# A change to a kernel

A Trainium2 kernel in raw Bass. Each change is traced through the code before it is run; then its result is given, and at the end why.

## The inputs

The reference program's inputs, by name, type and shape:

~~~text
x: float32 [8, 256, 256]
ctx_1024: float32 [8, 256, 256]
fside_Bx1xSxS2_0: float32 [8, 1, 256, 256]
L0_attn_in_proj_w: float32 [256, 1288]
L0_attn_conv_weight: float32 [768, 1, 4]
L0_attn_conv_bias: float32 [768]
L0_attn_dt_bias: float32 [8]
L0_attn_A_log: float32 [8]
L0_attn_D_param: float32 [8]
L0_attn_norm_weight: float32 [512]
L0_attn_out_proj_w: float32 [512, 256]
L0_xattn_Wq: float32 [1024, 256]
L0_xattn_Wk: float32 [1024, 256]
L0_xattn_Wv: float32 [1024, 256]
L0_xattn_Wo: float32 [256, 1024]
L0_ffn_g1: float32 [256]
L0_ffn_g2: float32 [256]
L0_ffn_wq: float32 [256, 256]
L0_ffn_wk: float32 [256, 64]
L0_ffn_wv: float32 [256, 64]
L0_ffn_wo: float32 [256, 256]
L0_ffn_gate: float32 [256, 4]
L0_ffn_w1: float32 [4, 256, 768]
L0_ffn_w2: float32 [4, 768, 256]
L0_ffn_w3: float32 [4, 256, 768]
~~~

## The kernel

This version passes the check below. Parts that the changes do not touch are left out, as marked.

~~~python
from contextlib import ExitStack
import numpy as np
import concourse.bass as bass
from concourse import mybir
F32 = mybir.dt.float32
I32 = mybir.dt.int32
FR = mybir.dt.float32r
ALU = mybir.AluOpType
ACT = mybir.ActivationFunctionType
AX_X = mybir.AxisListType.X
P = 128
B, S, D = 8, 256, 256
KD = D // P
TOK = B * S
GT = 4
NG = TOK // (P * GT)
GN = GT * P
QT = S // P
DI, NST, NH, HD, TAPS = 512, 128, 8, 64, 4
# ... lines 20 to 24 left out
XI = XH * XD
ET = XI // P
VW = XD + 1
AH, AKV, AD = 16, 4, 16
REP = AH // AKV
AQKV = (AH + 2 * AKV) * AD
AVW = AD + 1
RMS_EPS = 1.1920928955078125e-07
NE, HID = 4, 3 * D
HT = HID // P
NEG = -1e30
C_ID, C_UPTO, C_AFTER, C_CAUSAL, C_ROW, C_LOW = 0, 128, 256, 384, 640, 644
# ... lines 37 to 53 left out
def semaphores(nc, ctx, stage, names):
    return {n: ctx.enter_context(nc.semaphore(f"{stage}_{n}")) for n in names.split()}
# ... lines 56 to 58 left out
def split_matmul(pe, out, a, b, start, stop):
    (ah, al), (bh, bl) = a, b
    pe.matmul(out, ah, bl, start=start, stop=False)
    pe.matmul(out, al, bh, start=False, stop=False)
    return pe.matmul(out, ah, bh, start=False, stop=stop)
# ... lines 64 to 78 left out
def inverse_root(dve, ch, out, var, eps, tmp):
    ch.link(dve.tensor_scalar(tmp[1], var, eps, None, ALU.add))
    inverse_root_of(dve, ch, out, tmp)
# ... lines 82 to 89 left out
        ch.link(dve.scalar_tensor_tensor(out=out, in0=t, scalar=1.5, in1=out, op0=ALU.add, op1=ALU.mult))
# ... lines 91 to 98 left out
def transposes_in(pe, src, ident, banks, tiles, ready, done):
    for t in range(GT):
        pe.wait_ge(ready, t + 1)
        for k in range(tiles):
            ins = pe.transpose(banks[k][:, t * P:(t + 1) * P], src[:, t, k * P:(k + 1) * P], ident)
            if t == GT - 1:
                ins.then_inc(done, 1)
def part_high(act, out, psum, scale=None):
    if scale is None:
        return act.activation(out, psum, ACT.Copy)
    return act.activation(out, psum, ACT.Identity, scale=scale)
def part_low(dve, out, psum, high, scale=None):
    return dve.scalar_tensor_tensor(out=out, in0=psum, scalar=1.0 if scale is None else scale,
                                    in1=high.bitcast(F32), op0=ALU.mult, op1=ALU.subtract)
def load_weights(nc, ctx, I, W, K, XN, ps, stored):
# ... lines 114 to 118 left out
    with ExitStack() as own:
        st, mv, rstd, nt = (own.enter_context(nc.sbuf_tensor(f"w_{n}", shape, F32)) for n, shape in
                            (("st", [P, GT, 6]), ("mv", [P, GT, 2]), ("rstd", [P, GT]), ("nt", [P, 2, GT])))
        xn = own.enter_context(nc.sbuf_tensor("w_xn", [P, GT, D], F32))
# ... lines 123 to 159 left out
                    pool.tensor_tensor(W[n][1][:], raw[n][:], W[n][0][:].bitcast(F32), ALU.subtract).then_inc(s["low"], 1)
# ... lines 161 to 180 left out
                dve.tensor_tensor(W[n][1][:], raw[n][:], W[n][0][:].bitcast(F32), ALU.subtract).then_inc(s["low"], 1)
# ... lines 182 to 187 left out
def stage_mamba(nc, ctx, g, I, W, K, XN, XG, CX, ps, s, last):
    with ExitStack() as own:
        def sb(name, shape, dt=F32):
            return own.enter_context(nc.sbuf_tensor("a_" + name, shape, dt))
        y = sb("y", [P, GT, DI])
        st, nt = sb("st", [P, GT, 6]), sb("nt", [P, 2, GT])
        uh, ul = K["uh"], K["ul"]
# ... lines 195 to 207 left out
        ss, rs = sb("ss", [P, GT]), sb("rs", [P, GT])
        yh, yl = sb("yh", [P, GT, XT, P], FR), sb("yl", [P, GT, XT, P], FR)
        T, J, DB, YO, SM = ps[0:2], ps[2:4], ps[4:6], ps[6], ps[7]
        ZB = (YO, DB[1], T[1], DB[0])
        ident = K["const"][:, C_ID:C_ID + P]
        upto, after = K["const"][:, C_UPTO:C_UPTO + P], K["const"][:, C_AFTER:C_AFTER + P]
# ... lines 214 to 233 left out
        def _(pe):
# ... lines 235 to 289 left out
                pe.sem_inc(s["D"], 1)
# ... lines 291 to 311 left out
            def project(t):
                pe.wait_ge(s["yl"], t + 1)
                if t >= 2:
                    pe.wait_ge(s["res"], t - 1)
                for k in range(XT):
                    ins = split_matmul(pe, DB[t % 2][:, 0:D], (yh[:, t, k, :], yl[:, t, k, :]),
                                       [w[:, k, :] for w in W["wout"]], k == 0, k == XT - 1)
                ins.then_inc(s["O"], 1)
# ... lines 320 to 331 left out
        def _(act):
            act.wait_ge(s["dtp"], 1)
            act.activation(dtf, SM[0:NH, :], ACT.Copy).then_inc(s["dtf"], 1)
            for n in range(CT + 1):
                if n < CT:
# ... lines 337 to 340 left out
                    act.activation(cv[:, n % 2, :], J[n % 2][:], ACT.Identity, bias=K["tapb"][:, f:f + 1],
                                   scale=K["taps"][:, f, TAPS - 1:TAPS]).then_inc(s["cv"], 1)
# ... lines 343 to 355 left out
            def squares(t):
                act.wait_ge(s["yg"], t + 1)
                if t:
                    act.wait_ge(s["ss"], t)
                act.activation(sq, y[:, t, :], ACT.Square, accum_out=ss[:, t:t + 1]).then_inc(s["ss"], 1)
# ... lines 361 to 375 left out
        def _(dve):
            ch = Chain(dve, s["chain"])
            def convolve(n):
# ... lines 379 to 381 left out
                src = J[n % 2][:].rearrange("p (b l) -> p b l", b=2)
# ... lines 383 to 391 left out
            def activate(n):
                dve.wait_ge(s["th"], n + 1)
                dve.wait_ge(s["conv"], n + 1)
                dve.scalar_tensor_tensor(out=xs[:, ORDER[n], :], in0=th[:, n % 2, :], scalar=1.0, in1=cv[:, n % 2, :],
                                         op0=ALU.add, op1=ALU.mult).then_inc(s["xs"], 1)
# ... lines 397 to 401 left out
            dve.scalar_tensor_tensor(out=e[:], in0=r[:], scalar=-2.0, in1=v[:], op0=ALU.mult,
                                     op1=ALU.add).then_inc(s["nv"], 1)
# ... lines 404 to 425 left out
            def gates():
                for t in range(GT):
                    dve.wait_ge(s["zt"], t + 1)
                    dve.scalar_tensor_tensor(out=zg[:, t, :], in0=zg[:, t, :], scalar=1.0, in1=ZB[t][:],
                                             op0=ALU.add, op1=ALU.mult).then_inc(s["zg"], 1)
            def front(t):
# ... lines 432 to 441 left out
                dve.tensor_tensor(heads(xd[:, t % 2, :]), heads(T[t % 2][:]), wide(dt[:, t, :]), ALU.mult).then_inc(s["dx"], 1)
                dve.tensor_tensor(heads(y[:, t, :]), heads(T[t % 2][:]), wide(K["dpar"][:]), ALU.mult).then_inc(s["xd"], 1)
# ... lines 444 to 454 left out
            def mid(t):
                dve.wait_ge(s["Y"], t + 1)
                dve.wait_ge(s["xd"], t + 1)
                dve.tensor_tensor(y[:, t, :], y[:, t, :], J[t % 2][:], ALU.add).then_inc(s["y"], 1)
# ... lines 459 to 466 left out
            def low(t):
                dve.wait_ge(s["yh"], t + 1)
                part_low(dve, yl[:, t].rearrange("p k n -> p (k n)"), T[t % 2][:],
                         yh[:, t].rearrange("p k n -> p (k n)")).then_inc(s["yl"], 1)
            for i in range(GT + 1):
                if i < GT:
                    if i == 0:
                        gates()
                        dve.wait_ge(last["stored"], 48)
                    dve.wait_ge(s["xT"], i + 1)
# ... lines 477 to 483 left out
            dve.wait_ge(s["ss"], GT)
            inverse_root(dve, ch, rs[:], ss[:], 4 * DI * SSM_EPS, (nt[:, 0], nt[:, 1]))
            for t in range(GT):
                dve.wait_ge(s["O"], t + 1)
                dve.scalar_tensor_tensor(out=XG[:, t, :], in0=DB[t % 2][:, 0:D], scalar=rs[:, t:t + 1],
                                         in1=XN[:, t, :], op0=ALU.mult, op1=ALU.add).then_inc(s["res"], 1)
# ... lines 490 to 492 left out
def stage_cross(nc, ctx, g, W, K, XG, CX, ps, s, last):
    with ExitStack() as own:
        def sb(name, shape, dt=F32):
            return own.enter_context(nc.sbuf_tensor("b_" + name, shape, dt))
        st, rstd, nt = sb("st", [P, GT, 6]), sb("rstd", [P, GT]), sb("nt", [P, 2, GT])
        mv = K["moments"]
        xn = sb("xn", [P, GT, D])
        uh, ul = K["uh"], K["ul"]
# ... lines 501 to 510 left out
        ot = sb("ot", [P, GT, XI])
        PJ, S3, T2, O2 = ps[0], ps[1:4], ps[4:6], ps[6:8]
        ident = K["const"][:, C_ID:C_ID + P]
        NU = ET * 2
        NHD = 2 * NU
# ... lines 516 to 523 left out
        def _(pool):
            pool.memset(va[:, :, :, XD], 1.0).then_inc(s["ones"], 1)
        @block.tensor
        def _(pe):
            pe.wait_ge(s["cl"], 1)
            for n in range(NV):
                t, half = n // 2, n % 2
                bank = (PJ, *S3)[n % 4]
# ... lines 532 to 538 left out
            pe.wait_ge(s["ul"], KD)
            def project(j, which):
                n = 2 * j + which
                if n:
                    pe.wait_ge(s["qk"], n)
                else:
                    pe.wait_ge(s["va"], NV // 2)
                    pe.wait_ge(s["v"], NV // 2)
                w, x = (W["wq"], (uh, ul)) if which == 0 else (W["wk"], c)
                for k in range(KD):
                    ins = split_matmul(pe, PJ[:], [a[:, k, j * P:(j + 1) * P] for a in w],
                                       [a[:, k, :] for a in x], k == 0, k == KD - 1)
                ins.then_inc(s["QK"], 1)
            def scores(n):
# ... lines 553 to 556 left out
                if n >= 3:
                    pe.wait_ge(s["sm"], 2 * (n - 2))
# ... lines 559 to 562 left out
                ins.then_inc(s["S"], 1)
            def turn(n):
                pe.wait_ge(s["ex"], 2 * (n + 1))
# ... lines 566 to 571 left out
                ins.then_inc(s["T"], 1)
            def values(n):
# ... lines 574 to 583 left out
                ins.then_inc(s["PV"], 1)
            project(0, 0)
            project(0, 1)
            pe.wait_ge(s["ones"], 1)
# ... lines 588 to 602 left out
            def turn_heads(t, i):
                if t:
                    pe.wait_ge(s["ol"], 2 * t - 1 + i)
# ... lines 606 to 608 left out
                ins.then_inc(s["oT"], 1)
            def project_out(t, i):
                pe.wait_ge(s["ol"], 2 * t + i + 1)
# ... lines 612 to 616 left out
                ins.then_inc(s["R"], 1)
# ... lines 618 to 625 left out
        def _(act):
            act.activation(eh[:].rearrange("p (k n) -> p k n", k=KD), cr[:], ACT.Copy).then_inc(s["ch"], 1)
            for n in range(0, NV, 2):
                t, half, bank = n // 2, n % 2, (PJ, *S3)[n % 4]
                act.wait_ge(s["V"], n + 1)
                act.activation(va[:, t, half * 8:half * 8 + 8, 0:XD], bank[:].rearrange("p (h d) -> p h d", h=8),
                               ACT.Copy).then_inc(s["va"], 1)
            for k in range(KD):
                act.wait_ge(s["xnT"], k + 1)
                part_high(act, uh[:, k, :], T2[k][:]).then_inc(s["uh"], 1)
            def place(n):
                j, which = n // 2, n % 2
                act.wait_ge(s["QK"], n + 1)
                if j >= 2:
                    act.wait_ge(s["S"], 4 * (j - 1))
                act.activation((q, k_)[which][:, j % 2, :], PJ[:], ACT.Copy).then_inc(s["qk"], 1)
            place(0)
            place(1)
            for n in range(NHD):
                for qt in range(QT):
                    act.wait_ge(s["sm"], 2 * n + qt + 1)
                    act.activation(pp[:, n % 3, qt, :], pp[:, n % 3, qt, :], ACT.Exp, bias=nm[:, n % 4, qt:qt + 1],
                                   scale=-1.0).then_inc(s["ex"], 1)
                if n % 4 < 2 and n // 4 + 1 < ET:
                    place(2 * (n // 4 + 1) + n % 4)
            for t in range(GT):
                for i in range(2):
                    act.wait_ge(s["oT"], 2 * t + i + 1)
                    if t:
                        act.wait_ge(s["R"], 2 * t - 1 + i)
                    act.activation(o[0][:, 4 * i:4 * i + 4, :], T2[i][:].rearrange("p (k n) -> p k n", k=4),
                                   ACT.Copy).then_inc(s["oh"], 1)
        @block.vector
        def _(dve):
            ch = Chain(dve, s["chain"])
            inverse_root(dve, ch, rstd[:], mv[:, :, 1], LN_EPS, (nt[:, 0], nt[:, 1]))
            for t in range(GT):
                dve.tensor_scalar(xn[:, t, :], XG[:, t, :], mv[:, t, 0:1], rstd[:, t:t + 1],
                                  ALU.subtract, ALU.mult).then_inc(s["xn"], 1)
            dve.wait_ge(s["ch"], 1)
            dve.tensor_tensor(c[1], cr[:], c[0].bitcast(F32), ALU.subtract).then_inc(s["cl"], 1)
            for n in range(NV):
                if n % 2:
                    t, half, bank = n // 2, n % 2, (PJ, *S3)[n % 4]
                    dve.wait_ge(s["V"], n + 1)
                    dve.tensor_copy(va[:, t, half * 8:half * 8 + 8, 0:XD],
                                    bank[:].rearrange("p (h d) -> p h d", h=8)).then_inc(s["v"], 1)
            for k in range(KD):
                dve.wait_ge(s["uh"], k + 1)
                part_low(dve, ul[:, k, :], T2[k][:], uh[:, k, :]).then_inc(s["ul"], 1)
            def masked(n):
                b = n // 2 % 2
                dve.wait_ge(s["S"], n + 1)
                if n >= 3:
                    dve.wait_ge(s["T"], n - 2)
                for qt in range(QT):
                    dve.tensor_tensor_reduce(out=pp[:, n % 3, qt, :], in0=S3[n % 3][:, qt * S:(qt + 1) * S],
                                             in1=mask[:, b * QT + qt, :], scale=-1.0, scalar=3e38, op0=ALU.add,
                                             op1=ALU.min, accum_out=nm[:, n % 4, qt:qt + 1]).then_inc(s["sm"], 1)
            def place(n):
                dve.wait_ge(s["T"], n + 1)
                if n >= 2:
                    dve.wait_ge(s["PV"], n - 1)
                dve.tensor_copy(pt[:, n % 2, :], T2[n % 2][:]).then_inc(s["pt"], 1)
            def normalise(u):
                j, b = u // 2, u % 2
                dve.wait_ge(s["PV"], 2 * u + 2)
                src = O2[u % 2][:, 0:4 * VW].rearrange("p (h q d) -> p h q d", h=2, q=QT)
# ... lines 694 to 707 left out
            def add(t):
                dve.wait_ge(s["R"], 2 * t + 2)
                dve.tensor_tensor(XG[:, t, :], XG[:, t, :], O2[t % 2][:, 0:D], ALU.add).then_inc(s["res"], 1)
                dve.wait_ge(s["res"], t + 1)
                moments(dve, ch, XG[:, t, :], st[:, t, :], mv[:, t, :])
            for t in range(GT):
                for i in range(2):
                    dve.wait_ge(s["oh"], 2 * t + i + 1)
                    part_low(dve, o[1][:, 4 * i:4 * i + 4, :], T2[i][:].rearrange("p (k n) -> p k n", k=4),
                             o[0][:, 4 * i:4 * i + 4, :]).then_inc(s["ol"], 1)
# ... lines 718 to 721 left out
def stage_attention(nc, ctx, g, I, W, K, XN, XG, scratch, ps, s, last):
    with ExitStack() as own:
        def sb(name, shape, dt=F32):
            return own.enter_context(nc.sbuf_tensor("c_" + name, shape, dt))
        parts = sb("parts", [P, 2 * KD * GN], FR)
        qs = parts[:].rearrange("p (t g c d) -> p t g c d", t=GT, g=AKV, c=2)
        oh, ol = (x.rearrange("p (k n) -> p k n", k=KD) for x in (parts[:, 0:KD * GN], parts[:, KD * GN:2 * KD * GN]))
        st, mvn, rstn = sb("st", [P, GT, 6]), sb("mvn", [P, GT, 2]), sb("rstn", [P, GT])
        nt, nt2, roots = sb("nt", [P, 2, GT]), sb("nt2", [P, 2, 2, GT]), sb("roots", [P, 2, GT])
        rstd, scale = roots[:, 0], roots[:, 1]
        mv = K["moments"]
        ln = sb("ln", [P, GT, D])
        xr = sb("xr", [P, GT, D])
        sq, ss, rs = sb("sq", [P, D]), sb("ss", [P, GT]), sb("rs", [P, GT])
        uh, ul = K["uh"], K["ul"]
        NR, HALF = AH + AKV, AD // 2
        ra, rb = sb("ra", [P, 2, NR * AD]), sb("rb", [P, 2, NR * AD])
        rot = sb("rot", [P, 2, NR * AD])
        ks = sb("ks", [P, GT, AKV, 2, AD], FR)
        v = sb("v", [P, GT, AKV, AVW])
        qv = sb("qv", [P, 2, REP, GN], FR)
        kv = sb("kv", [P, 2, 2, GN], FR)
        qb = rot[:].rearrange("p a b -> p (a b)")[:, 0:GN]
        kT = sb("kT", [P, GN], FR)
        repeat = sb("repeat", [P, 2 * AKV, 2 * REP, AD], FR)
        NB = 3
        pp = sb("pp", [P, 4, NB * P])
        nm = sb("nm", [P, 4, QT])
        pt = sb("pt", [P, 4, NB * P])
        rc = sb("rc", [P, 2, 2 * QT])
        ot = sb("ot", [P, GT, AH * AD])
# ... lines 753 to 762 stand in the diff
        def _(sp):
            sp.dma_start(XN[:], I["x"][(g + 1) % NG]).then_inc(s["next_x"], 16)
# ... lines 765 to 771 stand in the diff
        def _(pool):
            pool.memset(v[:, :, :, AD], 1.0).then_inc(s["ones"], 1)
            pool.tensor_copy(repeat[:], identr.bitcast(F32).rearrange("p (a d) -> p a d", d=AD).unsqueeze(2)
                             .to_broadcast([P, 2 * AKV, 2 * REP, AD])).then_inc(s["repeat"], 1)
            for t in range(GT):
                pool.wait_ge(s["qkh"], 2 * t + 2)
                q = rot[:, t % 2, 0:AH * AD].rearrange("p (g d) -> p g d", g=AKV)
                k = rot[:, t % 2, AH * AD:NR * AD].rearrange("p (g d) -> p g d", g=AKV)
                pool.tensor_tensor(qs[:, t, :, 1, :], q, qs[:, t, :, 0, :].bitcast(F32), ALU.subtract).then_inc(s["qkl"], 1)
                pool.tensor_tensor(ks[:, t, :, 1, :], k, ks[:, t, :, 0, :].bitcast(F32), ALU.subtract).then_inc(s["qkl"], 1)
            for m in range(AKV):
                pool.wait_ge(s["built"], 3 * m + 1)
# ... lines 784 to 790 stand in the diff
            transposes_in(pe, xr, ident, TB, KD, s["xr"], s["xT"])
            pe.wait_ge(s["ul"], KD)
            for t in range(GT):
                for k in range(KD):
                    ins = split_matmul(pe, ps[t][:, 0:AQKV], (uh[:, k, t * P:(t + 1) * P], ul[:, k, t * P:(t + 1) * P]),
                                       [w[:, k, :] for w in W["aqkv"]], k == 0, k == KD - 1)
                ins.then_inc(s["QKV"], 1)
# ... lines 798 to 818 stand in the diff
                    at, w = (b * QT + qt) * P, (qt + 1) * P
                    for part in range(2):
                        ins = pe.matmul(SB[n % 3][:, qt * P:qt * P + w], qv[:, m % 2, r, at:at + P],
                                        kv[:, m % 2, part, b * S:b * S + w], start=part == 0, stop=part == 1)
                ins.then_inc(s["S"], 1)
            def turn(n):
                pe.wait_ge(s["ex"], 2 * (n + 1))
                if n >= 2:
                    pe.wait_ge((s["pta"], s["ptv"])[n % 2], n // 2)
                for i in range(NB):
                    ins = pe.transpose(TB[n % 2][:, i * P:(i + 1) * P], pp[:, n % 4, i * P:(i + 1) * P], ident)
                ins.then_inc(s["T"], 1)
            def values(n):
                u, hp = n // 2, n % 2
                b = where(n)[1]
                pe.wait_ge((s["pta"], s["ptv"])[n % 2], n // 2 + 1)
                if hp == 0 and u >= 2:
                    pe.wait_ge(s["o"], u - 1)
                for qt, i, kt in ((0, 0, 0), (1, 1, 0), (1, 2, 1)):
                    at = (hp * QT + qt) * AKV * AVW
                    ins = pe.matmul(OB[u % 2][:, at:at + AKV * AVW], pt[:, n % 4, i * P:(i + 1) * P],
                                    v[:, b * QT + kt].rearrange("p a b -> p (a b)"), start=kt == 0, stop=kt == qt)
                ins.then_inc(s["PV"], 1)
# ... lines 842 to 847 stand in the diff
            for i in range(3):
                build(i)
            scores(0)
            scores(1)
            for n in range(NHD + 1):
                if n + 2 < NHD:
                    scores(n + 2)
                if n < NHD:
                    turn(n)
                if n >= 1:
                    values(n - 1)
                if n % PER in (0, 2, 4) and n // PER + 1 < AKV:
                    build(3 * (n // PER + 1) + n % PER // 2)
                if n in NEXT:
                    k = NEXT.index(n)
                    if k == 0:
                        pe.wait_ge(s["built"], 3 * AKV)
                        pe.wait_ge(s["xn"], GT)
                    else:
                        pe.wait_ge(s["nl"], k)
# ... lines 868 to 882 stand in the diff
                act.wait_ge(s["xT"], k + 1)
                part_high(act, uh[:, k, :], TB[k][:], K["g1"][:, k:k + 1]).then_inc(s["uh"], 1)
            for t in range(GT):
                act.wait_ge(s["rot"], t + 1)
                q = rot[:, t % 2, 0:AH * AD].rearrange("p (g d) -> p g d", g=AKV)
                k = rot[:, t % 2, AH * AD:NR * AD].rearrange("p (g d) -> p g d", g=AKV)
                act.activation(qs[:, t, :, 0, :], q, ACT.Copy).then_inc(s["qkh"], 1)
# ... lines 890 to 904 stand in the diff
            for i in range(3):
                built(i)
            for n in range(NHD + 1):
                if n < NHD:
                    act.wait_ge(s["sm"], 2 * n + 1)
                    act.activation(pp[:, n % 4, 0:P], pp[:, n % 4, 0:P], ACT.Exp, bias=nm[:, n % 4, 0:1],
                                   scale=-1.0).then_inc(s["ex"], 1)
                    act.wait_ge(s["sm"], 2 * n + 2)
                    act.activation(pp[:, n % 4, P:NB * P], pp[:, n % 4, P:NB * P], ACT.Exp, bias=nm[:, n % 4, 1:2],
                                   scale=-1.0).then_inc(s["ex"], 1)
                if n >= 1 and n % 2:
                    place = n - 1
                    act.wait_ge(s["T"], place + 1)
                    if place >= 4:
                        act.wait_ge(s["PV"], place - 3)
                    act.activation(pt[:, place % 4, :], TB[place % 2][:, 0:NB * P], ACT.Copy).then_inc(s["pta"], 1)
                if n % PER in (1, 3, 5) and n // PER + 1 < AKV:
                    built(3 * (n // PER + 1) + n % PER // 2)
                if n - 2 in NEXT:
# ... lines 924 to 940 stand in the diff
            tmp = (nt[:, 0], nt[:, 1])
            ch.link(dve.tensor_scalar(nt2[:, 1, 0], mv[:, :, 1], LN_EPS, None, ALU.add))
            ch.link(dve.scalar_tensor_tensor(out=nt2[:, 1, 1], in0=nt2[:, 1, 0], scalar=RMS_EPS, in1=mv[:, :, 1],
                                             op0=ALU.mult, op1=ALU.add))
            inverse_root_of(dve, ch, roots[:], (nt2[:, 0], nt2[:, 1]))
            for t in range(GT):
                dve.tensor_scalar(xr[:, t, :], XG[:, t, :], mv[:, t, 0:1], scale[:, t:t + 1],
                                  ALU.subtract, ALU.mult).then_inc(s["xr"], 1)
            for t in range(GT):
                dve.tensor_scalar(ln[:, t, :], XG[:, t, :], mv[:, t, 0:1], rstd[:, t:t + 1],
                                  ALU.subtract, ALU.mult).then_inc(s["ln"], 1)
            for k in range(KD):
                dve.wait_ge(s["uh"], k + 1)
                part_low(dve, ul[:, k, :], TB[k][:], uh[:, k, :], K["g1"][:, k:k + 1]).then_inc(s["ul"], 1)
            def halves(ap):
                return ap.rearrange("p (h c d) -> p h c d", c=2, d=HALF)
            def table(t, i):
                return K["rope"][:, t % QT, i, :].unsqueeze(1).to_broadcast([P, NR, HALF])
            for t in range(GT):
                dve.wait_ge(s["QKV"], t + 1)
                src, a, b = halves(ps[t][:, 0:NR * AD]), halves(ra[:, t % 2]), halves(rb[:, t % 2])
                if t >= 2:
                    dve.wait_ge(s["rot"], t - 1)
                ch.then(dve.tensor_tensor(a, src, K["rope"][:, t % QT, 0, :].unsqueeze(1).unsqueeze(1)
                                          .to_broadcast([P, NR, 2, HALF]), ALU.mult))
                ch.then(dve.tensor_tensor(b[:, :, 0], src[:, :, 1], table(t, 1), ALU.mult))
                ch.then(dve.tensor_tensor(b[:, :, 1], src[:, :, 0], table(t, 2), ALU.mult))
                ch.then(dve.tensor_copy(v[:, t, :, 0:AD],
                                        ps[t][:, NR * AD:AQKV].rearrange("p (h d) -> p h d", d=AD)))
                ch.sync()
                if t >= 2:
                    dve.wait_ge(s["qkl"], 2 * (t - 1))
                dve.tensor_tensor(rot[:, t % 2, :], ra[:, t % 2, :], rb[:, t % 2, :], ALU.add).then_inc(s["rot"], 1)
            def masked(n):
                dve.wait_ge(s["S"], n + 1)
                if n >= 4:
                    dve.wait_ge(s["T"], n - 3)
                for qt in range(QT):
                    w = slice(qt * P, qt * P + (qt + 1) * P)
                    dve.tensor_tensor_reduce(out=pp[:, n % 4, w], in0=SB[n % 3][:, w], in1=causal[:, (QT - 1 - qt) * P:QT * P],
                                             scale=-AD ** -0.5, scalar=3e38, op0=ALU.add, op1=ALU.min,
                                             accum_out=nm[:, n % 4, qt:qt + 1]).then_inc(s["sm"], 1)
            def place(n):
                dve.wait_ge(s["T"], n + 1)
                if n >= 4:
                    dve.wait_ge(s["PV"], n - 3)
                dve.tensor_copy(pt[:, n % 4, :], TB[n % 2][:, 0:NB * P]).then_inc(s["ptv"], 1)
            def normalise(u):
                m, b, r = where(2 * u)
                h = m * REP + r
                dve.wait_ge(s["PV"], 2 * u + 2)
                src = OB[u % 2][:, 0:2 * QT * AKV * AVW].rearrange("p (h q d) -> p h q d", h=2, q=QT)
                o = rc[:, u % 2].rearrange("p (h q) -> p h q", h=2)
                ch.link(dve.reciprocal(o, src[:, :, :, m * AVW + AD]))
                dve.tensor_tensor(ot[:, b * QT:(b + 1) * QT, h * AD:(h + 2) * AD].rearrange("p q (h d) -> p h q d", h=2),
                                  src[:, :, :, m * AVW:m * AVW + AD],
                                  o.unsqueeze(3).to_broadcast([P, 2, QT, AD]), ALU.mult).then_inc(s["o"], 1)
            dve.wait_ge(s["next_x"], 16)
            normed(dve, ch, xr, XN, st, mvn, rstn, nt, s["xn"])
            for n in range(NHD + 3):
                if n < NHD:
                    masked(n)
                if n - 3 in NEXT:
                    k = NEXT.index(n - 3)
                    dve.wait_ge(s["nh"], k + 1)
                    part_low(dve, ul[:, k, :], BB[:], uh[:, k, :]).then_inc(s["nl"], 1)
                if 1 <= n <= NHD and (n - 1) % 2:
# ... lines 1008 to 1031 stand in the diff
        def sb(name, shape, dt=F32):
            return own.enter_context(nc.sbuf_tensor("e_" + name, shape, dt))
        acc = sb("acc", [P, NG, GT, D])
        yh, yl = sb("yh", [P, NG, KD, GN], FR), sb("yl", [P, NG, KD, GN], FR)
        comb = sb("comb", [P, NG, GT, NE])
        now = sb("now", [P, NG, GT, 2])
        raw = [sb("raw1", [P, KD, HID]), sb("raw3", [P, KD, HID]), sb("raw2", [P, HT, D])]
        weights = [[(sb(f"{n}_high{j}", shape, FR), sb(f"{n}_low{j}", shape, FR)) for n, shape in
                    (("w1", [P, KD, HID]), ("w3", [P, KD, HID]), ("w2", [P, HT, D]))] for j in range(2)]
        U1, U3, DN = ps[0:2], ps[2:4], ps[4:8]
        ident = K["const"][:, C_ID:C_ID + P]
        low_of = K["const"][:, C_LOW:C_LOW + NE * NE].rearrange("p (e j) -> p e j", e=NE)
        NT = NG * GT
        acc_in = ctx.enter_context(nc.semaphore("e_acc_in"))
        y_in = (s["y_in_0"], s["y_in_1"])
        with ExitStack() as own_gate:
            def sg(name, shape, dt=F32):
                return own_gate.enter_context(nc.sbuf_tensor("g_" + name, shape, dt))
            graw, gh, gl = sg("raw", [P, KD, NE]), sg("high", [P, KD, NE], FR), sg("low", [P, KD, NE], FR)
            lgf = sg("lgf", [NE, NG, GN])
            lg, ex, rank, tmp = (sg(n, [P, NT, NE]) for n in "lg ex rank tmp".split())
            mx, sm = sg("mx", [P, NT]), sg("sm", [P, NT])
            gt, eq = sg("gt", [P, NT, NE, NE]), sg("eq", [P, NT, NE, NE])
            block = own_gate.enter_context(nc.Block())
            @block.sync
            def _(sp):
                sp.dma_start(graw[:], I["gate"]).then_inc(s["gate_in"], 16)
                sp.wait_ge(stored, 48)
                for half in range(2):
                    g = slice(half * NG // 2, (half + 1) * NG // 2)
                    for t, src in ((yh, scratch["h"]), (yl, scratch["l"])):
                        sp.dma_start(t[:, g].bitcast(F32).rearrange("p g a b -> p g (a b)"),
                                     src[g].rearrange("g p a b -> p g (a b)")).then_inc(y_in[half], 16)
# ... lines 1065 to 1067 left out
            def _(act):
                for t, src in zip(raw, (I["w1"], I["w3"], I["w2"])):
                    act.dma_start(t[:], src[0]).then_inc(s["raw_in"], 16)
                act.wait_ge(s["gate_in"], 16)
                act.activation(gh[:], graw[:], ACT.Copy).then_inc(s["gh"], 1)
                act.wait_ge(s["raw_in"], 48)
                for i in range(3):
                    act.activation(weights[0][i][0][:], raw[i][:], ACT.Copy).then_inc(s["fh"], 1)
                for g in range(NG):
                    act.wait_ge(s["G"], g + 1)
                    act.activation(lgf[:, g, :], ps[g][0:NE, :], ACT.Copy).then_inc(s["lgf"], 1)
                act.wait_ge(s["lgm"], 1)
                act.activation(ex[:], ex[:], ACT.Exp).then_inc(s["gex"], 1)
# ... lines 1081 to 1097 left out
            def _(dve):
# ... lines 1099 to 1108 left out
                dve.tensor_tensor(ex[:], lg[:], mx[:].unsqueeze(2).to_broadcast([P, NT, NE]), ALU.subtract).then_inc(s["lgm"], 1)
# ... lines 1110 to 1128 left out
        with nc.Fori(0, NE // PAIR) as e:
            with nc.Block() as block:
                @block.sync
                def _(sp):
                    for j in range(PAIR):
                        for i, (t, src) in enumerate(zip(raw, sources)):
                            if j:
                                sp.wait_ge(s["wl"], i + 1)
                            sp.dma_start(t[:], src[(e * PAIR + 1 + j) % NE]).then_inc(s["next"], 16)
                    sp.wait_ge(s["next"], PAIR * 48)
# ... lines 1139 to 1145 left out
                def high(act, n):
                    G, m = n // HT, n % HT
                    act.wait_ge(s["p"], n + 1)
                    if G >= 2:
                        act.wait_ge(s["D"], GT * (G - 1))
                    act.activation(hh[:, G % 2, m, :], p3[:, n % 2, :], ACT.Copy).then_inc(s["hh"], 1)
                @block.scalar
                def _(act):
                    for n in range(PAIR * NH_):
# ... lines 1155 to 1158 left out
                        act.activation(th[:, n % 2, :], U1[n % 2][:], ACT.Tanh, scale=0.5).then_inc(s["th"], 1)
                        if n >= 1:
                            high(act, n - 1)
                        if n % NH_ in SPLIT:
# ... lines 1163 to 1165 left out
                            if j and i == 0:
                                act.wait_ge(s["D"], NG * GT)
                            act.activation(weights[1 - j][i][0][:], raw[i][:], ACT.Copy).then_inc(s["wh"], 1)
                    high(act, PAIR * NH_ - 1)
                @block.vector
                def _(dve):
                    dve.tensor_copy(now[:], comb[:, :, :, bass.ds(e * PAIR, PAIR)]).then_inc(s["now"], 1)
                    dve.wait_ge(s["now"], 1)
                    def hidden(n):
# ... lines 1175 to 1177 left out
                        dve.scalar_tensor_tensor(out=th[:, n % 2, :], in0=th[:, n % 2, :], scalar=1.0, in1=U1[n % 2][:],
                                                 op0=ALU.add, op1=ALU.mult).then_inc(s["q"], 1)
                        dve.wait_ge(s["q"], n + 1)
                        dve.tensor_tensor(p3[:, n % 2, :], th[:, n % 2, :], U3[n % 2][:], ALU.mult).then_inc(s["p"], 1)
                    def low(n):
                        G, m = n // HT, n % HT
                        dve.wait_ge(s["hh"], n + 1)
                        dve.tensor_tensor(hl[:, G % 2, m, :], p3[:, n % 2, :], hh[:, G % 2, m, :].bitcast(F32),
                                          ALU.subtract).then_inc(s["hl"], 1)
                    def add(G):
                        j, g = G // NG, G % NG
                        if j:
                            dve.wait_ge(s["acc"], GT * (G - NG + 1))
                        elif g == 0:
                            dve.wait_ge(acc_in, 16)
                        for t in range(GT):
                            dve.wait_ge(s["D"], G * GT + t + 1)
                            dve.scalar_tensor_tensor(out=acc[:, g, t, :], in0=DN[t][:, 0:D], scalar=now[:, g, t, j:j + 1],
                                                     in1=acc[:, g, t, :], op0=ALU.mult, op1=ALU.add).then_inc(s["acc"], 1)
# ... lines 1197 to 1206 left out
                def _(pe):
                    def up(n):
# ... lines 1209 to 1214 left out
                        for w, bank in ((w1, U1[n % 2]), (w3, U3[n % 2])):
                            for k in range(KD):
                                ins = split_matmul(pe, bank[:], [x[:, k, m * P:(m + 1) * P] for x in w],
                                                   (yh[:, g, k, :], yl[:, g, k, :]), k == 0, k == KD - 1)
                        ins.then_inc(s["U"], 1)
                    def down(G):
                        w2 = weights[G // NG][2]
                        pe.wait_ge(s["hl"], HT * (G + 1))
                        for t in range(GT):
                            if G:
                                pe.wait_ge(s["acc"], GT * (G - 1) + t + 1)
                            for m in range(HT):
                                ins = split_matmul(pe, DN[t][:, 0:D], (hh[:, G % 2, m, t * P:(t + 1) * P],
                                                                       hl[:, G % 2, m, t * P:(t + 1) * P]),
                                                   [x[:, m, :] for x in w2], m == 0, m == HT - 1)
                            ins.then_inc(s["D"], 1)
                    for n in range(PAIR * NH_):
                        up(n)
                        if n % HT == 1 and n // HT >= 1:
                            down(n // HT - 1)
                    down(PAIR * NG - 1)
            with nc.Block() as block:
                @block.sync
                def _(sp):
                    clear(sp, s)
        with nc.Block() as block:
            @block.sync
            def _(sp):
                sp.dma_start(out.rearrange("(g t p) d -> p g t d", p=P, t=GT), acc[:]).then_inc(s["out"], 16)
                sp.wait_ge(s["out"], 16)
# ... lines 1245 to 1251 stand in the diff
    with ExitStack() as ctx:
        def sb(name, shape, dt=F32):
            return ctx.enter_context(nc.sbuf_tensor(name, shape, dt))
        ps = [ctx.enter_context(nc.psum_tensor(f"bank{i}", [P, 512], F32)) for i in range(8)]
        K = {"const": sb("const", [P, C_N])}
        scratch = dict(
            res=nc.dram_tensor("residual", (NG, P, GT, D), F32, kind="Internal").ap(),
            h=nc.dram_tensor("x2_high", (NG, P, KD, GN), F32, kind="Internal").ap(),
            l=nc.dram_tensor("x2_low", (NG, P, KD, GN), F32, kind="Internal").ap())
        sC = semaphores(nc, ctx, "c", SEM_C)
        with ExitStack() as attn:
            sA = semaphores(nc, attn, "a", SEM_A)
            sB = semaphores(nc, attn, "b", SEM_B)
            def sb(name, shape, dt=F32):
                return attn.enter_context(nc.sbuf_tensor(name, shape, dt))
            K["rope"], K["taps"], K["tapb"], K["nw"] = sb("rope", [P, QT, 3, AD // 2]), sb("taps", [P, CT, TAPS]), sb("tapb", [P, CT]), sb("nw", [P, XT])
            K["moments"] = sb("moments", [P, GT, 2])
            K["uh"], K["ul"] = sb("uh", [P, KD, GN], FR), sb("ul", [P, KD, GN], FR)
            K["identr"] = sb("identr", [P, P], FR)
            K["g1"], K["g2"] = sb("g1", [P, KD]), sb("g2", [P, KD])
            K["dtb"], K["alog"], K["A"], K["dpar"] = sb("dtb", [P, NH]), sb("alog", [P, NH]), sb("A", [P, NH]), sb("dpar", [P, NH])
            W = {}
            for n, shape in (("win", [P, KD, PROJ]), ("wout", [P, XT, D]), ("wq", [P, KD, XI]), ("wk", [P, KD, XI]),
                             ("wv", [P, KD, XI]), ("wo", [P, ET, D]), ("aqkv", [P, KD, AQKV]), ("awo", [P, KD, D])):
                W[n] = (sb(n + "_high", shape, FR), sb(n + "_low", shape, FR))
            XN, XG = sb("XN", [P, GT, D]), sb("XG", [P, GT, D])
            CX = sb("context", [P, KD, GN]), sb("mask", [P, GT, S])
            load_weights(nc, ctx, I, W, K, XN, ps, sC["stored"])
# ... lines 1280 to 1285 left out
def kernel(x, ctx_1024, fside_Bx1xSxS2_0, L0_attn_in_proj_w, L0_attn_conv_weight, L0_attn_conv_bias, L0_attn_dt_bias,
# ... lines 1287 to 1292 left out
    def rows(w):
        w = _np.asarray(w)
        return w.reshape(w.shape[0] // P, P, -1).transpose(1, 0, 2)
# ... lines 1296 to 1317 left out
    I = {n: nc.dram_tensor(f"in_{n}", a.shape, F32, kind="ExternalInput").ap()
                           for n, a in ((n, arrays[f"in_{n}"]) for n in laid)}
# ... lines 1320 to 1323 left out
~~~

## The check

Each version is built for the chip and then run in the instruction-level simulator with its race detector on. The run must end, and the outputs must be finite and agree with the reference within bounds. A version can fail by a data race, a semaphore race, a deadlock, NaN or inf, wrong values, a read of memory that it has not written, or a refusal by the build. The simulator fills memory that was never written with NaN and refuses most reads of bytes that still belong to an earlier tile.

## Change 1, to the kernel above

~~~diff
--- before.py
+++ after.py
@@ -753,10 +753,19 @@
         ident, identr = K["const"][:, C_ID:C_ID + P], K["identr"][:]
         causal = K["const"][:, C_CAUSAL:C_CAUSAL + QT * P]
         BB, SB, TB, OB = ps[0], ps[1:4], ps[4:6], ps[6:8]
+        RB = (*SB, OB[0])
         NHD = 2 * AH
         PER = 2 * REP
         NEXT = (NHD - 12, NHD - 8)
         block = own.enter_context(nc.Block())
+        FIRST = 2
+        BANKS = (BB, OB[0], OB[1])
+        def rows(r):
+            return K["const"][:, C_ROW + r:C_ROW + r + 1]
+        def half(t, hf):
+            return t[:, :, hf * 2 * P:(hf + 1) * 2 * P]
+        def turned(bank):
+            return bank[:].rearrange("p (k n) -> p k n", k=KD)
         def where(n):
             return n // PER, n % PER // REP, n % REP
         @block.sync
@@ -765,7 +774,7 @@
             clear(sp, last)
             sp.wait_ge(s["xh"], GT)
             sp.dma_start(scratch["res"][g], XG[:]).then_inc(s["stored"], 16)
-            sp.wait_ge(s["l2"], KD)
+            sp.wait_ge(s["l2"], 2 * KD)
             sp.dma_start(scratch["h"][g], oh.bitcast(F32)).then_inc(s["stored"], 16)
             sp.dma_start(scratch["l"][g], ol.bitcast(F32)).then_inc(s["stored"], 16)
         @block.gpsimd
@@ -784,7 +793,9 @@
                 if m >= 2:
                     pool.wait_ge(s["S"], PER * (m - 1))
                 for r in range(REP):
-                    pool.tensor_scalar(qv[:, m % 2, r, :], qb, K["const"][:, C_ROW + r:C_ROW + r + 1], None,
+                    if m == 0 and r < FIRST:
+                        continue
+                    pool.tensor_scalar(qv[:, m % 2, r, :], qb, rows(r), None,
                                        ALU.mult).then_inc(s["qv"], 1)
         @block.tensor
         def _(pe):
@@ -798,21 +809,24 @@
             pe.wait_ge(s["qkl"], 2 * GT)
             def build(i):
                 m, what = i // 3, i % 3
-                if i:
+                bank = BANKS[i] if i < 3 else BB
+                if i >= 3:
                     pe.wait_ge(s["built"], i)
                 if what:
-                    pe.matmul(BB[:], repeat[:, 2 * m + what - 1].rearrange("p a d -> p (a d)"), kT[:], start=True,
+                    pe.matmul(bank[:], repeat[:, 2 * m + what - 1].rearrange("p a d -> p (a d)"), kT[:], start=True,
                               stop=True).then_inc(s["B"], 1)
                     return
                 for t in range(GT):
-                    ins = pe.transpose(BB[:, t * P:(t + 1) * P].bitcast(FR), qs[:, t, m].rearrange("p a b -> p (a b)"), identr)
+                    ins = pe.transpose(bank[:, t * P:(t + 1) * P].bitcast(FR), qs[:, t, m].rearrange("p a b -> p (a b)"), identr)
                 ins.then_inc(s["B"], 1)
             def scores(n):
                 m, b, r = where(n)
                 if n % PER == 0:
                     pe.wait_ge(s["built"], 3 * m + 3)
-                if n % PER < REP:
-                    pe.wait_ge(s["qv"], REP * m + r + 1)
+                if n == 0:
+                    pe.wait_ge(s["qva"], FIRST)
+                if n % PER < REP and n >= FIRST:
+                    pe.wait_ge(s["qv"], REP * m + r + 1 - FIRST)
                 if n >= 3:
                     pe.wait_ge(s["sm"], 2 * (n - 2))
                 for qt in range(QT):
@@ -842,6 +856,12 @@
             for t in range(GT):
                 ins = pe.transpose(SB[2][:, t * P:(t + 1) * P].bitcast(FR), ks[:, t].rearrange("p g c d -> p (g c d)"), identr)
             ins.then_inc(s["kB"], 1)
+            def turn_half(hf, src, bank, done):
+                for k in range(KD):
+                    for t in range(QT):
+                        ins = pe.transpose(bank[:, (k * QT + t) * P:(k * QT + t + 1) * P],
+                                           src[:, hf * QT + t, k * P:(k + 1) * P], ident)
+                ins.then_inc(done, 1)
             pe.wait_ge(s["ones"], 1)
             pe.wait_ge(s["repeat"], 1)
             pe.wait_ge(s["kT"], 1)
@@ -868,15 +888,25 @@
                     for t in range(GT):
                         ins = pe.transpose(BB[:, t * P:(t + 1) * P], xr[:, t, k * P:(k + 1) * P], ident)
                     ins.then_inc(s["xnT"], 1)
-            pe.wait_ge(s["o"], NHD // 2)
-            transposes_in(pe, ot, ident, TB, KD, s["o"], s["oT"])
-            pe.wait_ge(s["ol"], KD)
-            for t in range(GT):
+                if n == NHD - 2:
+                    pe.wait_ge(s["o"], (NHD - REP) // 2)
+                    turn_half(0, ot, BB, s["oT"])
+            def project(t):
+                pe.wait_ge(s["ol"], t // QT + 1)
                 for k in range(KD):
-                    ins = split_matmul(pe, ps[t][:, 0:D], (oh[:, k, t * P:(t + 1) * P], ol[:, k, t * P:(t + 1) * P]),
+                    ins = split_matmul(pe, RB[t][:, 0:D], (oh[:, k, t * P:(t + 1) * P], ol[:, k, t * P:(t + 1) * P]),
                                        [w[:, k, :] for w in W["awo"]], k == 0, k == KD - 1)
                 ins.then_inc(s["R"], 1)
-            transposes_in(pe, xr, ident, TB, KD, s["xr2"], s["x2T"])
+            pe.wait_ge(s["sm"], 2 * NHD)
+            project(0)
+            project(1)
+            pe.wait_ge(s["o"], NHD // 2)
+            turn_half(1, ot, TB[0], s["oT"])
+            project(2)
+            project(3)
+            for hf in range(2):
+                pe.wait_ge(s["xr2"], QT * (hf + 1))
+                turn_half(hf, xr, TB[1 - hf], s["x2T"])
         @block.scalar
         def _(act):
             for k in range(KD):
@@ -890,15 +920,19 @@
                 act.activation(ks[:, t, :, 0, :], k, ACT.Copy).then_inc(s["qkh"], 1)
             def built(i):
                 m, what = i // 3, i % 3
+                bank = BANKS[i] if i < 3 else BB
                 act.wait_ge(s["B"], i + 1)
                 if what == 0:
                     if m:
-                        act.wait_ge(s["qv"], REP * m)
-                    ins = act.activation(qb, BB[:], ACT.Copy)
+                        act.wait_ge(s["qv"], REP * m - FIRST)
+                    else:
+                        for r in range(FIRST):
+                            act.activation(qv[:, 0, r, :], bank[:], ACT.Copy, scale=rows(r)).then_inc(s["qva"], 1)
+                    ins = act.activation(qb, bank[:], ACT.Copy)
                 else:
                     if m >= 2:
                         act.wait_ge(s["S"], PER * (m - 1))
-                    ins = act.activation(kv[:, m % 2, what - 1, :], BB[:], ACT.Copy)
+                    ins = act.activation(kv[:, m % 2, what - 1, :], bank[:], ACT.Copy)
                 ins.then_inc(s["built"], 1)
             act.wait_ge(s["kB"], 1)
             act.activation(kT[:], SB[2][:], ACT.Copy).then_inc(s["kT"], 1)
@@ -924,17 +958,24 @@
                     k = NEXT.index(n - 2)
                     act.wait_ge(s["xnT"], k + 1)
                     part_high(act, uh[:, k, :], BB[:]).then_inc(s["nh"], 1)
-            for k in range(KD):
-                act.wait_ge(s["oT"], k + 1)
-                part_high(act, oh[:, k, :], TB[k][:]).then_inc(s["oh"], 1)
-            for t in range(GT):
+                if n == NHD - 1:
+                    act.wait_ge(s["oT"], 1)
+                    part_high(act, half(oh, 0), turned(BB)).then_inc(s["oh"], 1)
+            def squares(t):
                 act.wait_ge(s["h"], t + 1)
                 if t:
                     act.wait_ge(s["ss"], t)
                 act.activation(sq[:], ln[:, t, :], ACT.Square, accum_out=ss[:, t:t + 1]).then_inc(s["ss"], 1)
-            for k in range(KD):
-                act.wait_ge(s["x2T"], k + 1)
-                part_high(act, oh[:, k, :], TB[k][:], K["g2"][:, k:k + 1]).then_inc(s["h2"], 1)
+            squares(0)
+            act.wait_ge(s["oT"], 2)
+            part_high(act, half(oh, 1), turned(TB[0])).then_inc(s["oh"], 1)
+            for t in range(1, GT):
+                squares(t)
+            act.wait_ge(s["R"], GT)
+            for hf in range(2):
+                act.wait_ge(s["x2T"], hf + 1)
+                for k in range(KD):
+                    part_high(act, half(oh, hf)[:, k, :], turned(TB[1 - hf])[:, k, :], K["g2"][:, k:k + 1]).then_inc(s["h2"], 1)
         @block.vector
         def _(dve):
             ch = Chain(dve, s["chain"])
@@ -1008,24 +1049,42 @@
                     place(n - 1)
                 if n >= 3 and n % 2:
                     normalise((n - 3) // 2)
-            for k in range(KD):
-                dve.wait_ge(s["oh"], k + 1)
-                part_low(dve, ol[:, k, :], TB[k][:], oh[:, k, :]).then_inc(s["ol"], 1)
-            for t in range(GT):
+                if n == NHD:
+                    dve.wait_ge(s["oh"], 1)
+                    part_low(dve, half(ol, 0), turned(BB), half(oh, 0)).then_inc(s["ol"], 1)
+            def add(t):
                 dve.wait_ge(s["R"], t + 1)
                 dve.wait_ge(s["ln"], t + 1)
-                dve.tensor_tensor(ln[:, t, :], ln[:, t, :], ps[t][:, 0:D], ALU.add).then_inc(s["h"], 1)
-            for t in range(GT):
+                dve.tensor_tensor(ln[:, t, :], ln[:, t, :], RB[t][:, 0:D], ALU.add).then_inc(s["h"], 1)
+            def add_x(t):
                 dve.wait_ge(s["h"], t + 1)
                 dve.tensor_tensor(XG[:, t, :], XG[:, t, :], ln[:, t, :], ALU.add).then_inc(s["xh"], 1)
-            dve.wait_ge(s["ss"], GT)
-            inverse_root(dve, ch, rs[:], ss[:], D * RMS_EPS, tmp)
-            for t in range(GT):
-                dve.tensor_scalar(xr[:, t, :], ln[:, t, :], rs[:, t:t + 1], float(D) ** 0.5,
-                                  ALU.mult, ALU.mult).then_inc(s["xr2"], 1)
-            for k in range(KD):
-                dve.wait_ge(s["h2"], k + 1)
-                part_low(dve, ol[:, k, :], TB[k][:], oh[:, k, :], K["g2"][:, k:k + 1]).then_inc(s["l2"], 1)
+            def norm(hf):
+                dve.wait_ge(s["ss"], QT * (hf + 1))
+                two = slice(hf * QT, (hf + 1) * QT)
+                inverse_root(dve, ch, rs[:, two], ss[:, two], D * RMS_EPS, (nt[:, 0, two], nt[:, 1, two]))
+                for t in range(hf * QT, (hf + 1) * QT):
+                    dve.tensor_scalar(xr[:, t, :], ln[:, t, :], rs[:, t:t + 1], float(D) ** 0.5,
+                                      ALU.mult, ALU.mult).then_inc(s["xr2"], 1)
+            def low(hf):
+                for k in range(KD):
+                    dve.wait_ge(s["h2"], hf * KD + k + 1)
+                    part_low(dve, half(ol, hf)[:, k, :], turned(TB[1 - hf])[:, k, :], half(oh, hf)[:, k, :],
+                             K["g2"][:, k:k + 1]).then_inc(s["l2"], 1)
+            add(0)
+            add(1)
+            dve.wait_ge(s["oh"], 2)
+            part_low(dve, half(ol, 1), turned(TB[0]), half(oh, 1)).then_inc(s["ol"], 1)
+            norm(0)
+            add(2)
+            add_x(0)
+            add(3)
+            add_x(1)
+            norm(1)
+            low(0)
+            add_x(2)
+            add_x(3)
+            low(1)
             ch.sync()
 def stage_experts(nc, ctx, I, K, scratch, out, ps, s, stored):
     with ExitStack() as own:
@@ -1245,7 +1304,7 @@
 SEM_A = ("next_ctx next_mask dtp dtf dtT J cv conv th xs Z zt zg nv e a chain av D Dhalf L small dec SM "
          "xT dx xd M xdd Y y YO yo yg ss yT yh yl O res")
 SEM_B = "ones cl v V xn xnT uh ul qk QK sm S ex pt T o PV ol oT oh res R ch va chain"
-SEM_C = ("qv xn xnT nh nl repeat kB kT next_x xh stored l2 ones qkh qkl xr xT ul uh QKV rot built B sm S ex pta ptv T o PV oT ol R xr2 x2T ln ss "
+SEM_C = ("qva qv xn xnT nh nl repeat kB kT next_x xh stored l2 ones qkh qkl xr xT ul uh QKV rot built B sm S ex pta ptv T o PV oT ol R xr2 x2T ln ss "
          "oh h h2 chain")
 SEM_E = ("fh gate_in y_in_0 y_in_1 raw_in gh gl G lgf GT lgm gex chain next now wh wl U th q p hh hl D acc out")
 def decoder_layer(nc, I, out):
~~~

### Trace

1. Hunks in diff order.
   - Setup: `RB` = ps1, ps2, ps3, ps6; `FIRST`=2; `BANKS` = ps0, ps6, ps7; helpers `rows`, `half`, `turned`.
   - Sync: the `l2` wait goes from 2 to 4.
   - Pool: rows r=0,1 of m=0 are skipped.
   - PE build and scores: the first three builds use `BANKS`; new wait on `qva`; `qv` counts are lowered by 2.
   - PE: new `turn_half`. The tail becomes half-wise: BB, then `project` into `RB`, then TB0, then TB1 and TB0 for x2.
   - Act: two scaled copies into `qv`; half-wise `oh`; `squares` interleaved; `h2` counts to 4.
   - DVE: half-wise `ol`, `norm`, `low`, with the adds interleaved.
   - SEM_C gains `qva`.

2. Builds 0 to 2. The PE waits `qkl` 8 first, so the pool reads of `rot` and the DVE reads of ps0..3 are over. Builds 0, 1, 2 write ps0, ps6, ps7 with no wait between them, and act reads each after `B` >= i+1. Could `values(0)` overwrite ps6 too early? `scores(0)` waits `built` 3, which the third act copy gives, and it precedes `values(0)` on the PE. `build(3)` waits `built` 3 before reusing BB. These orders hold.

3. `qv` counts. Pool gives 2 increments for m=0 and 4 for each later m. `scores(2)` waits 4*0+2+1-2=1, `scores(3)` waits 2, `scores(8)` (m=1, r=0) waits 3, `scores(27)` (m=3, r=3) waits 14, the total. `scores(0)` waits `qva` 2, which also covers n=1. `built(3)` waits `qv` 2 before rewriting `qb`, so both pool reads are done. At m=2 the pool rewrites `qv[:, 0, 0:2]` after `S` >= 8, which follows the `qva` wait.

4. Is `ACT.Copy` with `scale=rows(r)` legal? The operand is a [P,1] fp32 column, and the engine takes a pointer scale. `part_high` uses `Identity` for such a scale, so the form is new among the printed lines. The Trainium skill does not say that Copy refuses it; a small build risk remains.

5. Half 0 of `ot`. At PE n=30 the wait is `o` >= (32-4)/2=14. `normalise(13)` covers n=26,27, that is m=3, b=0, r=2,3, so all of b=0 is written. The DVE runs it at n=29 and needs PV 28 from PE n=28. `values(29)` on the PE already needs `place(29)` from DVE n=30, so the wait cannot close a cycle. Is BB free? Its last DVE read is the `nl` part at n=27, ahead of `normalise(13)` in the strict FIFO, with chain waits between.

6. Crossing at the loop's end. Act n=31 issues both exps and place 30 before waiting `oT` 1, so the PE's turn(31) and values(30) are fed. DVE n=32 runs place(31) before `wait_ge(s["oh"], 1)`, so values(31) is fed. normalise(15) follows at n=33. No cycle is found.

7. Projection. `sm` 64 ends all reads of ps1..3. project(0) and project(1) wait `ol` 1. `turn_half(1)` waits `o` 16 and writes TB0, whose last reader was act place 30; values(30) waited `pta` 16. project(3) writes ps6 after `o` 16, so normalise(14) has read it. `RB[t]` in `add` names the same banks.

8. Tail progress: DVE add(0), add(1) need R 2. Act squares(0) needs h 1, then `oT` 2, and `oh` reaches 2. DVE writes `ol` 2, and act squares(1) gives `ss` 2. norm(0), add(2) with R 3, add(3) with R 4 follow, then squares(2) and (3) bring `ss` 4 for norm(1). Each wait has an earlier supplier. Act waits R 4 before it overwrites `oh`; `h2` carries that to the DVE's writes of `ol`. `l2` ends at 4 and `xh` at 4, matching sync.

9. Layout. `turn_half` writes column (k*2+t)*128, and `turned` reads [p, k, 256]; `half(oh, hf)` covers columns hf*256..+256. x2 half 0 goes to TB[1] and half 1 to TB[0] on PE, act and DVE alike. TB0 is reused for x2 half 1 after project(2) waited `ol` 2.

10. x2 evacuation. In the removed lines k=0 lay in TB[0] and k=1 in TB[1], so a DVE read of k=0 ran beside an act read of another bank. Now one bank holds both k. Act issues
    `part_high(act, half(oh, hf)[:, k, :], turned(TB[1 - hf])[:, k, :], ...).then_inc(s["h2"], 1)`
    for k=0 and k=1 back to back, and DVE does
    `dve.wait_ge(s["h2"], hf * KD + k + 1)` and reads the same bank.
    Does anything hold the DVE's k=0 read until act's k=1 read ends? With hf=1, DVE passes at `h2` 3, while act's k=1 copy, which gives `h2` 4, is reading columns 256..511 of TB[0]. The only other order is act's own queue.

11. Is that a fault? The Trainium skill's PSUM page says that ScalarE and VectorE reads of one bank and quadrant at once raise `PSUM_COLLISION`, disjoint columns included, and return wrong data. Both instructions cover all 128 partitions of a 2 KiB bank.

12. Can the overlap occur in time? For hf=0 the DVE has norm(1) between, which probably lets act finish. For hf=1, act waits for xr2 4 and four fp32 transposes; meanwhile DVE does two lows and two adds of 256 columns. By about the time `h2` reaches 3 the DVE is at or near low(1), and act's k=1 read of a few hundred ns starts at once. Overlap is likely. The `ot` halves avoid this by reading a whole bank in one act instruction before `oh`.

13. Weighing. Counts, data order and progress close on the printed lines. What remains unordered is act's k=1 read against DVE's k=0 read of TB[0] (and of TB[1] for hf=0), a bank conflict and not a clash of bytes. If the detector tracks only overlapping bytes with a write, the version would pass; as the chip's rule stands, the forecast is a PSUM bank conflict, with the Copy scale a lesser risk.

Verdict before the run: it fails with a data race (chance of passing: 48 in 100).

### Result

The version failed with a data race.

~~~text
PsumBankConflict: PSUM bank conflict (core 0): DVE READ(bank5) and the earlier Activation READ(bank5) both use PSUM bank 5, partitions 0-31, and nothing orders them: the earlier instruction is Activation instruction #270 and engine DVE is only synchronized with Activation instructions through #269.
Prior Instruction I-3288 : ACT Activation out=[dt.float32r@c_parts_set+512:[[2048, 128], [1, 256]]] in=[dt.float32@bank5_set+256:[[512, 128], [1, 256]], 0, dt.float32@g2_set+1:[[2, 128], [1, 1]], 0] func=ActivationFunctionType.Identity  update:S[c_h2]++1
Current Instruction I-3723 : DVE TensorScalarPtr wait:S[c_h2]>=1 out=[dt.float32r@c_parts_set+1024:[[2048, 128], [1, 256]]] in=[dt.float32@bank5_set:[[512, 128], [1, 256]], dt.float32@g2_set:[[2, 128], [1, 1]], dt.float32@c_parts_set:[[2048, 128], [1, 256]]] op0=AluOpType.mult reverse0=False op1=AluOpType.subtract reverse1=False apply_transpose=False is_tensor_scalar_addr=False is_scalar_tensor_tensor=True is_tensor_tensor_scan=False negate_second_output=False  update:S[c_l2]++1
~~~

## Trying a fix

Step 10 found it. Bank5 is `TB[1]`, half 0: Activation #270 reads from `bank5_set+256` (k=1), while the DVE's k=0 read waits `c_h2` >= 1, reaching only #269. `low` must wait for both reads of its half; the one line covers `TB[0]` too.

~~~diff
--- before.py
+++ after.py
@@ -1069,5 +1069,5 @@
             def low(hf):
                 for k in range(KD):
-                    dve.wait_ge(s["h2"], hf * KD + k + 1)
+                    dve.wait_ge(s["h2"], (hf + 1) * KD)
                     part_low(dve, half(ol, hf)[:, k, :], turned(TB[1 - hf])[:, k, :], half(oh, hf)[:, k, :],
                              K["g2"][:, k:k + 1]).then_inc(s["l2"], 1)
~~~

`low(0)` now waits `h2` 2 and `low(1)` waits `h2` 4, so each bank's two Activation reads end before the DVE's first read of it. Activation's supply needs `R` and `x2T`, whose `xr2` comes from `norm(1)`, ahead of `low(0)`; no cycle arises. Increments of the next half come later on the same engine and cannot disturb the count. The remaining risk is a fault at an earlier group or value check that the stop at bank 5 hid. Chance of passing: 88 in 100.

The patched version passed the check.

The pass confirms the missing order: each of the two `low` calls now waits for both Activation reads of its bank; the patched version was not run on a chip. The patch cures the fault and gives up only the overlap of the DVE's k=0 read with Activation's k=1 read. At k=1 the wait repeats a count already met. The forecast's "earlier group" is wrong: a stop can hide only what runs after it. Its supply line is inexact too: `x2T` 1 needs only `xr2` 2, from `norm(0)`, and `x2T` 2 needs `xr2` 4, from `norm(1)`. Both calls stand ahead of `low(0)`, so no cycle shows on the printed lines; `norm` also rests on `Chain` and `inverse_root_of`, which are not fully printed.

## Why change 1 failed

The rule that decides it is on the Trainium skill's PSUM page: accesses are kept apart by bank and quadrant, two reads from different engines included, so disjoint columns do not help. Before the change k=0 lay in `TB[0]` and k=1 in `TB[1]`, and a wait per k was enough.

On a chip, that page gives `PSUM_COLLISION` and mostly wrong data whenever the two reads overlap. How often they overlap is not run.

The trace in hindsight. Step 10 decided it, with step 11 supplying the rule: it asked what holds the DVE's k=0 read until act's k=1 read ends, and found only act's own queue. Step 12 is a timing guess: "which probably lets act finish" favoured hf=1, whereas the reported pair belongs to hf=0. `norm(1)` gives no order there, since its wait on `ss` is met by `squares(3)`, which stands ahead of both x2 reads on act. The first run settles step 13's doubt about a byte-only detector. It settles step 4's build risk as well, since that version was built and ran as far as the x2 reads. The patched version's pass bears out the values that `ACT.Copy` gives with a pointer scale, and the counts and progress of steps 3 and 8, as far as the check tests them.

To carry over. When a change moves two pieces that were in separate PSUM banks into one bank, recheck each per-piece wait between any two engines that access it. Every two accesses by different engines to one bank and quadrant, reads included, must be ordered one way or the other, and a wait for the earlier piece does not order the access to the later piece.
